# Layer-0 attention pipeline: Scalar-engine ordering around the per-chunk statistics and xT evacuation

A Trainium2 kernel in raw Bass, reviewed for correctness before it was run.

## The reference

~~~python
import numpy as np
import jax
import jax.numpy as jnp
def _softmax(x, axis=-1):
    return jax.nn.softmax(x, axis=axis)
def _gelu(x):
    return jax.nn.gelu(x, approximate=True)
def _silu(x):
    return jax.nn.silu(x)
def _sigmoid(x):
    return jax.nn.sigmoid(x)
def _layernorm(x, axis=-1, eps=1e-5):
    m = jnp.mean(x, axis=axis, keepdims=True)
    v = jnp.var(x, axis=axis, keepdims=True)
    return (x - m) / jnp.sqrt(v + eps)
def _scatter_add(tgt, idx, src, axis=0):
    return tgt.at[idx].add(src)
def _segment_sum(src, seg, n):
    return jax.ops.segment_sum(src, seg, n)
kernel_name = 'mk_conv_preact_d2_conv_nhwc128_1a0757'
def setup_inputs(seed: int = 0):
    np.random.seed(seed)
    _w = jnp.asarray
    def _rec_inputs():
        import jax
        import jax.numpy as jnp
        _gk = jax.random.key(seed)
        x = -0.000125 + 0.9999 * jax.random.normal(jax.random.fold_in(_gk, 1), (16, 128, 128, 128), jnp.float32)
        return x
    x = _rec_inputs()
    def _L0_conv_setup():
        import jax, jax.numpy as jnp
        import numpy as np
        HEADS = 4
        DIM_HEAD = 32
        LN_EPS = 1e-05
        def _linear_attention(x, w_qkv, w_out, b_out, g_ln, b_ln):
            b, H, W, c = x.shape
            n = H * W
            scale = DIM_HEAD ** (-0.5)
            qkv = jnp.einsum('bxyc,cf->bxyf', x, w_qkv)
            q, k, v = jnp.split(qkv, 3, axis=-1)
            def to_bhdn(t):
                t = t.reshape(b, n, HEADS, DIM_HEAD)
                return jnp.transpose(t, (0, 2, 3, 1))
            q, k, v = (to_bhdn(q), to_bhdn(k), to_bhdn(v))
            q = jax.nn.softmax(q, axis=-2) * scale
            k = jax.nn.softmax(k, axis=-1)
            context = jnp.einsum('bhdn,bhen->bhde', k, v)
            out = jnp.einsum('bhde,bhdn->bhen', context, q)
            out = jnp.transpose(out, (0, 3, 1, 2)).reshape(b, H, W, HEADS * DIM_HEAD)
            out = jnp.einsum('bxyf,fc->bxyc', out, w_out) + b_out
            mean = jnp.mean(out, axis=-1, keepdims=True)
            var = jnp.mean(jnp.square(out - mean), axis=-1, keepdims=True)
            return (out - mean) / jnp.sqrt(var + LN_EPS) * g_ln + b_ln
        key = jax.random.key(seed)
        ks = jax.random.split(key, 3)
        b, H, W, c = (16, 128, 128, 128)
        hidden = HEADS * DIM_HEAD
        x = jax.random.normal(ks[0], (b, H, W, c), dtype=jnp.float32)
        w_qkv = jax.random.normal(ks[1], (c, 3 * hidden), dtype=jnp.float32) * (1.0 / np.sqrt(c))
        w_out = jax.random.normal(ks[2], (hidden, c), dtype=jnp.float32) * (1.0 / np.sqrt(hidden))
        b_out = jnp.zeros((c,), dtype=jnp.float32)
        g_ln = jnp.ones((1, 1, 1, c), dtype=jnp.float32)
        b_ln = jnp.zeros((1, 1, 1, c), dtype=jnp.float32)
        return {'x': x, 'w_qkv': w_qkv, 'w_out': w_out, 'b_out': b_out, 'g_ln': g_ln, 'b_ln': b_ln}
    _L0_conv_all = _L0_conv_setup()
    _L0_conv_in = {k: v for k, v in _L0_conv_all.items() if k in ('w_qkv', 'w_out', 'b_out', 'g_ln', 'b_ln', )}
    del _L0_conv_all
    def _L1_conv_setup():
        import jax, jax.numpy as jnp
        import numpy as np
        EPS = 1e-06
        def kernel_to_freq_2d(kernel, H, W):
            C, kh, kw = kernel.shape
            th = (jnp.arange(kh) - kh // 2) % H
            tw = (jnp.arange(kw) - kw // 2) % W
            TH, TW = jnp.meshgrid(th, tw, indexing='ij')
            padded = jnp.zeros((C, H, W), dtype=kernel.dtype).at[:, TH, TW].set(kernel)
            return jnp.fft.fft2(padded, axes=(1, 2))
        def heinsen_scan_log(log_coeffs, log_values):
            def op(left, right):
                la, lb = left
                ra, rb = right
                return (la + ra, jnp.logaddexp(ra + lb, rb))
            _, log_h = jax.lax.associative_scan(op, (log_coeffs, log_values), axis=0)
            return log_h
        key = jax.random.key(seed)
        ks = jax.random.split(key, 7)
        B, H, W, C, k = (4, 128, 128, 128, 7)
        fan_in = k * k
        x = jax.random.normal(ks[0], (B, H, W, C), dtype=jnp.float32)
        A_kernel = jax.random.normal(ks[1], (C, k, k), dtype=jnp.float32) / np.sqrt(fan_in)
        B_kernel = jax.random.normal(ks[2], (C, k, k), dtype=jnp.float32) / np.sqrt(fan_in)
        gate_A_kernel = jax.random.normal(ks[3], (C, k, k), dtype=jnp.float32) * 0.02
        gate_B_kernel = jax.random.normal(ks[4], (C, k, k), dtype=jnp.float32) * 0.02
        W_out = jax.random.normal(ks[5], (C, C), dtype=jnp.float32) / np.sqrt(C)
        b_out = jnp.zeros((C,), dtype=jnp.float32)
        return dict(x=x, A_kernel=A_kernel, B_kernel=B_kernel, gate_A_kernel=gate_A_kernel, gate_B_kernel=gate_B_kernel, W_out=W_out, b_out=b_out, T=8)
    _L1_conv_all = _L1_conv_setup()
    _L1_conv_in = {k: v for k, v in _L1_conv_all.items() if k in ('A_kernel', 'B_kernel', 'gate_A_kernel', 'gate_B_kernel', 'W_out', 'b_out', )}
    del _L1_conv_all
    return {
        "x": x,
        "L0_conv_w_qkv": _L0_conv_in["w_qkv"],
        "L0_conv_w_out": _L0_conv_in["w_out"],
        "L0_conv_b_out": _L0_conv_in["b_out"],
        "L0_conv_g_ln": _L0_conv_in["g_ln"],
        "L0_conv_b_ln": _L0_conv_in["b_ln"],
        "L1_conv_A_kernel": _L1_conv_in["A_kernel"],
        "L1_conv_B_kernel": _L1_conv_in["B_kernel"],
        "L1_conv_gate_A_kernel": _L1_conv_in["gate_A_kernel"],
        "L1_conv_gate_B_kernel": _L1_conv_in["gate_B_kernel"],
        "L1_conv_W_out": _L1_conv_in["W_out"],
        "L1_conv_b_out": _L1_conv_in["b_out"],
    }
def reference(x, L0_conv_w_qkv, L0_conv_w_out, L0_conv_b_out, L0_conv_g_ln, L0_conv_b_ln, L1_conv_A_kernel, L1_conv_B_kernel, L1_conv_gate_A_kernel, L1_conv_gate_B_kernel, L1_conv_W_out, L1_conv_b_out):
    import jax
    import jax.numpy as jnp
    def _L0_conv_ref(x, w_qkv, w_out, b_out, g_ln, b_ln):
        import jax, jax.numpy as jnp
        import numpy as np
        HEADS = 4
        DIM_HEAD = 32
        LN_EPS = 1e-05
        def _linear_attention(x, w_qkv, w_out, b_out, g_ln, b_ln):
            b, H, W, c = x.shape
            n = H * W
            scale = DIM_HEAD ** (-0.5)
            qkv = jnp.einsum('bxyc,cf->bxyf', x, w_qkv)
            q, k, v = jnp.split(qkv, 3, axis=-1)
            def to_bhdn(t):
                t = t.reshape(b, n, HEADS, DIM_HEAD)
                return jnp.transpose(t, (0, 2, 3, 1))
            q, k, v = (to_bhdn(q), to_bhdn(k), to_bhdn(v))
            q = jax.nn.softmax(q, axis=-2) * scale
            k = jax.nn.softmax(k, axis=-1)
            context = jnp.einsum('bhdn,bhen->bhde', k, v)
            out = jnp.einsum('bhde,bhdn->bhen', context, q)
            out = jnp.transpose(out, (0, 3, 1, 2)).reshape(b, H, W, HEADS * DIM_HEAD)
            out = jnp.einsum('bxyf,fc->bxyc', out, w_out) + b_out
            mean = jnp.mean(out, axis=-1, keepdims=True)
            var = jnp.mean(jnp.square(out - mean), axis=-1, keepdims=True)
            return (out - mean) / jnp.sqrt(var + LN_EPS) * g_ln + b_ln
        return _linear_attention(x, w_qkv, w_out, b_out, g_ln, b_ln)
    def _L1_conv_ref(x, A_kernel, B_kernel, gate_A_kernel, gate_B_kernel, W_out, b_out, T):
        import jax, jax.numpy as jnp
        import numpy as np
        EPS = 1e-06
        def kernel_to_freq_2d(kernel, H, W):
            C, kh, kw = kernel.shape
            th = (jnp.arange(kh) - kh // 2) % H
            tw = (jnp.arange(kw) - kw // 2) % W
            TH, TW = jnp.meshgrid(th, tw, indexing='ij')
            padded = jnp.zeros((C, H, W), dtype=kernel.dtype).at[:, TH, TW].set(kernel)
            return jnp.fft.fft2(padded, axes=(1, 2))
        def heinsen_scan_log(log_coeffs, log_values):
            def op(left, right):
                la, lb = left
                ra, rb = right
                return (la + ra, jnp.logaddexp(ra + lb, rb))
            _, log_h = jax.lax.associative_scan(op, (log_coeffs, log_values), axis=0)
            return log_h
        B, H, W, C = x.shape
        def ifft_real(z_bhwc):
            return jnp.fft.ifft2(z_bhwc.transpose(0, 3, 1, 2), axes=(2, 3)).real.transpose(0, 2, 3, 1)
        A_f = kernel_to_freq_2d(A_kernel, H, W).transpose(1, 2, 0)
        B_f = kernel_to_freq_2d(B_kernel, H, W).transpose(1, 2, 0)
        gA_f = kernel_to_freq_2d(gate_A_kernel, H, W).transpose(1, 2, 0)
        gB_f = kernel_to_freq_2d(gate_B_kernel, H, W).transpose(1, 2, 0)
        x_f = jnp.fft.fft2(x.transpose(0, 3, 1, 2), axes=(2, 3)).transpose(0, 2, 3, 1)
        gate_A = jax.nn.sigmoid(ifft_real(gA_f[None] * x_f))
        gate_B = jax.nn.sigmoid(ifft_real(gB_f[None] * x_f))
        a_spatial = ifft_real(jnp.broadcast_to(A_f[None], (B, H, W, C)))
        b_spatial = ifft_real(B_f[None] * x_f)
        a_t = a_spatial * gate_A
        b_t = b_spatial * gate_B
        gate_seq = jnp.tile(a_t[None], (T, 1, 1, 1, 1))
        h_tilde_seq = jnp.tile(b_t[None], (T, 1, 1, 1, 1))
        log_z = -jax.nn.softplus(-gate_seq)
        log_coeffs = -jax.nn.softplus(gate_seq)
        log_values = log_z + jnp.log(jax.nn.softplus(h_tilde_seq) + EPS)
        log_h = heinsen_scan_log(log_coeffs, log_values)
        h_final = jnp.exp(log_h[-1])
        return h_final @ W_out + b_out
    def _gn(v, G=32, eps=1e-5):
        B_, H_, W_, C_ = v.shape
        g = v.reshape(B_, H_, W_, G, C_ // G)
        m = jnp.mean(g, axis=(1, 2, 4), keepdims=True)
        s = jnp.var(g, axis=(1, 2, 4), keepdims=True)
        return ((g - m) / jnp.sqrt(s + eps)).reshape(v.shape)
    def _ln_c(v, eps=1e-6):
        m = jnp.mean(v, axis=-1, keepdims=True)
        s = jnp.var(v, axis=-1, keepdims=True)
        return (v - m) / jnp.sqrt(s + eps)
    def _ln_t(v, eps=1e-5):
        m = jnp.mean(v, axis=-1, keepdims=True)
        s = jnp.var(v, axis=-1, keepdims=True)
        return (v - m) / jnp.sqrt(s + eps)
    def _to_tokens(v):
        B_, H_, W_, C_ = v.shape
        return v.reshape(B_, H_ * W_, C_)
    def _from_tokens(t, like):
        return t.reshape(like.shape)
    x = x + _L0_conv_ref(_gn(x), L0_conv_w_qkv, L0_conv_w_out, L0_conv_b_out, L0_conv_g_ln, L0_conv_b_ln)
    x = x + _L1_conv_ref(_gn(x), L1_conv_A_kernel, L1_conv_B_kernel, L1_conv_gate_A_kernel, L1_conv_gate_B_kernel, L1_conv_W_out, L1_conv_b_out, 8)
    return x
_drawn_inputs = setup_inputs
def setup_inputs(seed=0):
    import zlib
    import numpy as np
    out = dict(_drawn_inputs(seed))
    spreads = {'L0_conv_b_out': (0.0, 0.1),
     'L0_conv_g_ln': (1.0, 0.2),
     'L0_conv_b_ln': (0.0, 0.1),
     'L1_conv_b_out': (0.0, 0.1)}
    factors = {'L1_conv_A_kernel': 8.0, 'L1_conv_gate_A_kernel': 8.0, 'L1_conv_gate_B_kernel': 4.47}
    for name, (base, spread) in spreads.items():
        noise = np.random.default_rng([zlib.crc32(name.encode()), seed]).standard_normal(out[name].shape)
        drawn = base * np.exp(spread * noise) if base else spread * noise
        out[name] = jnp.asarray(drawn.astype(out[name].dtype))
    for name, factor in factors.items():
        out[name] = (out[name] * factor).astype(out[name].dtype)
    return out
~~~

## The kernel before

This version failed with a data race:

~~~text
RaceCondition: Single-core race (core 0)
WRITE(junk) without proper synchronization with prior op WRITE(junk) which is Activation instruction #177, but this WRITE is only synchronized with Activation instructions through #176.
Prior Instruction I-9479 : ACT Activation wait:S[b_queries]>=0 out=[dt.float32@junk_set:[[1024, 128], [1, 1024]], dt.float32@part_sums_set+16:[[32, 128], [1, 1]]] in=[dt.float32@psR0_set:[[1024, 128], [1, 1024]], 0, 1, 0] func=ActivationFunctionType.Square 
Current Instruction I-9483 : ACT Activation wait:S[b_queries]>=0 out=[dt.float32@junk_set:[[1024, 128], [1, 1024]], dt.float32@part_sums_set+17:[[32, 128], [1, 1]]] in=[dt.float32@psR1_set:[[1024, 128], [1, 1024]], 0, 1, 0] func=ActivationFunctionType.Square 
~~~

Parts that the change does not touch are left out, as marked.

~~~python
from contextlib import ExitStack
import numpy as np
import concourse.bass as bass
from concourse import mybir
F32 = mybir.dt.float32
BF16 = mybir.dt.bfloat16
ALU = mybir.AluOpType
ACT = mybir.ActivationFunctionType
AX = mybir.AxisListType
P = 128
IMGS, HT, WD, C = 16, 128, 128, 128
N = HT * WD
HEADS, DH = 4, 32
GROUP = 4
GN_EPS, LN_EPS, H_EPS = 1e-5, 1e-5, 1e-6
KS = 7
TAPS = KS * KS
STEPS = 8
EXP_MAX = 30.0
A_FREE = 1.0 - 0.5 ** STEPS
TPC = 8
CT = TPC * P
NCH = N // CT
ROWS_CH = CT // WD
BR, BC_ = 16, 8
NP_, NQ = HT // BR, WD // BC_
PADL = 3
QUADS = [(0, 0, 0, 0), (0, 1, 0, 2), (1, 0, 10, 0), (1, 1, 10, 2)]
QSIZE = [(BR - r0) * (BC_ - c0) for _, _, r0, c0 in QUADS]
QBASE = [0, 4 * QSIZE[0], 0, 4 * QSIZE[2]]
WIDE = 4 * (QSIZE[0] + QSIZE[1])
NARROW = 4 * (QSIZE[2] + QSIZE[3])
NARROW_K = 6 * BC_
CB = 4
NBLK = C // CB
TC = 2
TRING = 4
GCH = 16
NGRP = C // GCH
BPG = GCH // CB
ZI, ZJ = 2 * BR + 5, 2 * BC_ + 5
# ... lines 42 to 49 left out
def build(nc, x, w_qkv, w_out0, b_out0, g_ln, b_ln, kB, kGB, kA, kGA, w_out1, b_out1,
          ident_d, group_d, head_d, sel_d, out):
    x1_d = nc.dram_tensor("x1_scratch", (IMGS, NQ + 1, HT, BC_, C), F32).ap()
    wide_d = nc.dram_tensor("toeplitz_wide", (C // TC, P, TC * WIDE), BF16).ap()
    narrow_d = nc.dram_tensor("toeplitz_narrow", (C // TC, NARROW_K, TC * NARROW), BF16).ap()
    norm_d = nc.dram_tensor("norm_rows", (IMGS, 2, C), F32).ap()
    with ExitStack() as whole:
        def keep(name, shape, dt=F32):
            return whole.enter_context(nc.sbuf_tensor(name, shape, dt))
# ... lines 59 to 77 left out
def setup(nc, kB, kGB, ident_d, group_d, sel_d, b_ln, wide_d, narrow_d, ident, group, bln_col):
    NB = BR * 2 + 6 * 2
    BANKS = 4
    TPG = GCH // TC
    with ExitStack() as ctx:
        sb = lambda n, s, d=F32: ctx.enter_context(nc.sbuf_tensor(n, s, d))
        ps = lambda n, s, d=F32: ctx.enter_context(nc.psum_tensor(n, s, d))
        sem = lambda n: ctx.enter_context(nc.semaphore(n))
# ... lines 86 to 98 left out
        NCONST = 6
# ... lines 100 to 175 left out
def layer0(nc, x, w_qkv, w_out0, b_out0, g_ln, head_d, x1_d, ident, group, sums2):
    CHUNKS = IMGS * NCH
    W1 = C + 1
    BK = 96
    STORES = 16 * (TPC + 1)
    with ExitStack() as ctx:
        sb = lambda n, s, d=F32: ctx.enter_context(nc.sbuf_tensor(n, s, d))
        ps = lambda n, s, d=F32: ctx.enter_context(nc.psum_tensor(n, s, d))
        sem = lambda n: ctx.enter_context(nc.semaphore(n))
# ... lines 185 to 215 left out
        M = sb("M", [P, C])
# ... lines 217 to 243 left out
        t_ready = sem("b_xT_turned")
        t_taken = sem("b_xT_taken")
        s_red = sem("b_sums_reduced")
        s_stat = sem("b_grouped")
# ... lines 248 to 286 left out
        NCONST = 5
# ... lines 288 to 299 left out
                image(img, NCH)
            image(IMGS, 3)
        def indices(img, n):
            return (img + 2) * NCH + n, (img + 1) * NCH + n, img * NCH + n
        def x_chunk(img, n):
            return x[img].rearrange("(n p t) c -> n p t c", p=P, t=TPC)[n]
        @block.sync
        def _(sp):
            for dst, src in ((wqkv[:], w_qkv), (head[:], head_d), (wo[:], w_out0),
                             (brow[:], b_out0.partition_broadcast(P)),
                             (grow[:], g_ln.partition_broadcast(P))):
                sp.dma_start(dst, src).then_inc(s_const, 16)
            def load_a(img, n):
                sp.dma_start(xa[n % 2][:], x_chunk(img, n)).then_inc(s_xa[n % 2], 16)
            def image(img, steps):
                for n in range(steps):
                    ga, gb, gc = indices(img, n)
                    if live(img, gb):
                        sp.wait_ge(ctx_done, upto(gb - 1))
                        sp.dma_start(xb[n % 2][:], x_chunk(img + 1, n)).then_inc(s_xb[n % 2], 16)
                    if live(img, ga + 1):
                        sp.wait_ge(t_ready, upto(ga))
                        load_a(img + 2 + (n + 1) // NCH, (n + 1) % NCH)
                    if live(img, gc + 1):
                        k = (n + 1) % 4
                        if not isinstance(img, int) or gc + 1 >= 4:
                            sp.wait_ge(s_store[k], img * (STORES * NCH // 4) + (n + 1) // 4 * STORES)
                        sp.wait_ge(g_done, upto(gc - 2))
                        sp.dma_start(xc[k][:, :, 0:C], x_chunk(img + (n + 1) // NCH, (n + 1) % NCH)
                                     ).then_inc(s_xc[k], 16)
                    if live(img, gc - 2):
                        m, k = (n - 2) % NCH, (n - 2) % 4
                        sp.wait_ge(s_x1, gc - 1)
                        at = img if n >= 2 else img - 1
                        rows = x1_d[at, :, ROWS_CH * m:ROWS_CH * (m + 1)].rearrange("q h j c -> h q j c")
                        cut = TPC - PADL
                        for t in range(TPC):
                            to = rows[:, 0:NQ, PADL + t] if t < cut else rows[:, 1:NQ + 1, t - cut]
                            sp.dma_start(to, xc[k][:, t, 0:C]).then_inc(s_store[k], 16)
                        sp.dma_start(rows[:, 0, 0:PADL], xc[k][15:P:16, cut:, 0:C]).then_inc(s_store[k], 16)
            load_a(0, 0)
            all_images(sp, image)
            for k in range(4):
                sp.wait_ge(s_store[k], STORES * CHUNKS // 4)
        @block.tensor
        def _(pe):
            pe.wait_ge(s_const, 16 * NCONST)
            pe.wait_ge(s_chain, 14)
            def buffer(n, turn):
                return psR[(n + turn) % 2]
            def turn_q(img, n, gb):
                m = (n - 2) % NCH
                pe.wait_ge(s_qn, gb - 1)
                pe.wait_ge(q_subbed, upto(gb))
                out = buffer(n, 0)
                for t in range(TPC):
                    mm = nc.tensor.transpose(out[:, t * P:(t + 1) * P], q[m % 2][:, t, :], ident[:])
                mm.then_inc(qt_ready, 1)
            def gram_of(img, n, gc):
                m = (n - 3) % NCH
                pe.wait_ge(s_x1, gc - 2)
                if m == 0:
                    pe.wait_ge(g_taken, img)
                v = xc[m % 4]
                for t in range(TPC):
                    mm = nc.tensor.matmul(psG[:, 0:W1], v[:, t, 0:C], v[:, t, :],
                                          start=(m == 0 and t == 0), stop=(m == NCH - 1 and t == TPC - 1))
                mm.then_inc(g_done, 1)
            def turn_ek(n, ga, gb):
                pe.wait_ge(k_exped, gb)
                pe.wait_ge(t_taken, upto(ga))
                out = buffer(n, 1)
                for t in range(TPC):
                    mm = nc.tensor.transpose(out[:, t * P:(t + 1) * P], ekT[:, t * P:(t + 1) * P], ident[:])
                mm.then_inc(e_ready, 1)
            def context(img, n, gb):
                m = (n - 1) % NCH
                k, owner = m % 2, img + 1 if n else img
                pe.wait_ge(ek_ready, gb)
                pe.wait_ge(s_xb[k], owner * (8 * NCH) + m // 2 * 16 + 16)
                pe.wait_ge(acc_done, upto(gb - 1))
                for t in range(TPC):
                    mm = nc.tensor.matmul(psC[:, 0:C], ek[:, t, :], xb[k][:, t, :],
                                          start=(t == 0), stop=(t == TPC - 1))
                mm.then_inc(ctx_done, 1)
            def keys(img, n, ga, gb):
                if n == 0:
                    pe.wait_ge(s_wk, img + 2)
                pe.wait_ge(qt_taken, upto(gb - 1))
                pe.wait_ge(q_subbed, upto(gb))
                pe.wait_ge(t_taken, gb + 1)
                out = buffer(n, 2)
                for hf in range(2):
                    mm = nc.tensor.matmul(out[:, hf * 512:(hf + 1) * 512], wqk[:, C:2 * C],
                                          xT[n][:, hf * 512:(hf + 1) * 512], start=True, stop=True)
                mm.then_inc(k_ready, 1)
            def queries(img, n, gb):
                if n == 0:
                    pe.wait_ge(s_wq, img + 2)
                pe.wait_ge(ek_ready, upto(gb))
                out = buffer(n, 3)
                for hf in range(2):
                    nc.tensor.matmul(out[:, hf * 512:(hf + 1) * 512].rearrange("p (t d) -> p t d", d=P),
                                     ones[:], bk[:].to_broadcast([BK, 4, P]), start=True, stop=False)
                    for t in range(4 * hf, 4 * hf + 4):
                        mm = nc.tensor.matmul(out[:, t * P:(t + 1) * P], xT[n][:, t * P:(t + 1) * P],
                                              wqk[:, 0:C], start=False, stop=(t % 4 == 3))
                mm.then_inc(q_ready, 1)
            def project(img, n, gc):
                m = (n - 1) % NCH
                if m == 0:
                    pe.wait_ge(s_mready, img + 1)
                pe.wait_ge(qt_taken, gc)
                pe.wait_ge(s_y, upto(gc - 1))
                for t in range(TPC):
                    mm = nc.tensor.matmul(psO[:, t * C:(t + 1) * C], qT[m][:, t * P:(t + 1) * P], M[:],
                                          start=True, stop=True)
                mm.then_inc(o_ready, 1)
            def turn_x(img, n, ga, gb):
                k = n % 2
                pe.wait_ge(s_xa[k], (img + 2) * (8 * NCH) + n // 2 * 16 + 16)
                pe.wait_ge(k_exped, upto(gb + 1))
                pe.wait_ge(t_taken, upto(ga - 1))
                out = buffer(n, 4)
                for t in range(TPC):
                    mm = nc.tensor.transpose(out[:, t * P:(t + 1) * P], xa[k][:, t, :], ident[:])
                mm.then_inc(t_ready, 1)
            def image(img, steps):
                for n in range(steps):
                    ga, gb, gc = indices(img, n)
                    if live(img, gb - 2):
                        turn_q(img, n, gb)
                    if n == 1 and image_live(img):
                        pe.wait_ge(s_m, img * 7 + 6)
                        nc.tensor.matmul(psC[:, 384:512], ctxT[:], wo[:], start=True, stop=True).then_inc(s_m, 1)
                    if live(img, gc - 3):
                        gram_of(img, n, gc)
                    if n == 0 and image_live(img + 1):
                        pe.wait_ge(s_red, img + 2)
                        nc.tensor.matmul(psC[:, 128:130], group[:], sums1[:], start=True, stop=True
                                         ).then_inc(s_stat, 1)
                    if live(img, gb - 1):
                        turn_ek(n, ga, gb)
                        if n == 0:
                            context(img, n, gb)
                    if live(img, gb):
                        if n == 0:
                            pe.wait_ge(s_shb, img + 2)
                            nc.tensor.matmul(psC[0:BK, 256:256 + P], shb[:], wqkv[:, 0:C], start=True, stop=True
                                             ).then_inc(s_tq, 1)
                        keys(img, n, ga, gb)
                    if live(img, gb - 1) and n:
                        context(img, n, gb)
                    if live(img, gb):
                        queries(img, n, gb)
                    if n == 0 and image_live(img):
                        pe.wait_ge(s_m, img * 7 + 2)
                        nc.tensor.transpose(psC[:, 128:256], accn[:], ident[:]).then_inc(s_m, 1)
                    if live(img, gc - 1):
                        project(img, n, gc)
                    if n == 0 and image_live(img):
                        pe.wait_ge(s_m, img * 7 + 4)
                        nc.tensor.matmul(psC[:, 256:384], wqkv[:, 2 * C:3 * C], ctxg[:], start=True, stop=True
                                         ).then_inc(s_m, 1)
                    if live(img, ga):
                        turn_x(img, n, ga, gb)
            all_images(pe, image)
        @block.scalar
        def _(act):
            def image(img, steps):
                for n in range(steps):
                    ga, gb, gc = indices(img, n)
                    if live(img, gb - 2):
                        act.wait_ge(qt_ready, gb - 1)
                        act.wait_ge(o_ready, upto(gc - 1))
                        nc.scalar.copy(qT[(n - 2) % NCH][:], psR[n % 2][:]).then_inc(qt_taken, 1)
                    if live(img, gb - 1):
                        act.wait_ge(e_ready, gb)
                        act.wait_ge(ctx_done, upto(gb - 1))
                        nc.scalar.copy(ek[:].rearrange("p t c -> p (t c)"), psR[(n + 1) % 2][:]).then_inc(ek_ready, 1)
                        act.wait_ge(q_subbed, gb)
                        v = q[(n - 1) % 2]
                        nc.scalar.activation(v[:], v[:], ACT.Exp).then_inc(s_qexp, 1)
                    if live(img, gb):
                        act.wait_ge(s_nmax, gb + 1)
                        act.wait_ge(e_ready, upto(gb))
                        nc.scalar.activation(ekT[:], psR[n % 2][:], ACT.Exp, bias=nmax[:, n + 1:n + 2],
                                             accum_out=ksum_c[:, n:n + 1]).then_inc(k_exped, 1)
                        nc.scalar.activation(corr[:, n:n + 1], nmax[:, n:n + 1], ACT.Exp, bias=nmax[:, n + 1:n + 2],
                                             scale=-1.0).then_inc(s_corr, 1)
                    if n == 0 and image_live(img):
                        act.wait_ge(s_m, img * 7 + 3)
                        nc.scalar.activation(ctxg[:], psC[:, 128:256], ACT.Identity, bias=norm_old[:, 1:2],
                                             scale=norm_old[:, 0:1]).then_inc(s_m, 1)
                    if live(img, gc - 1):
                        act.wait_ge(o_ready, gc)
                        act.wait_ge(s_vsum, upto(gc - 1))
                        nc.scalar.activation(sqo[:].rearrange("p t c -> p (t c)"), psO[:], ACT.Square
                                             ).then_inc(s_sqo, 1)
                    if live(img, ga):
                        act.wait_ge(t_ready, ga + 1)
                        act.wait_ge(q_ready, upto(gb + 1))
                        if image_live(img + 1):
                            act.wait_ge(s_red, img + 2)
                        src = psR[n % 2][:]
                        nc.scalar.activation(junk[:], src, ACT.Square, accum_out=part_sums[:, 1, n:n + 1])
                        nc.scalar.activation(xT[n][:], src, ACT.Identity, accum_out=part_sums[:, 0, n:n + 1]
                                             ).then_inc(t_taken, 1)
            all_images(act, image)
        @block.vector
        def _(dve):
            t = Tally(dve, s_chain)
            t.then(nc.vector.memset(ones[:], 1.0 / 32))
            t.then(nc.vector.memset(acc[:], 0.0))
            t.then(nc.vector.memset(nmax[:, 0:1], 3.0e38))
            t.then(nc.vector.memset(ksum[:, 0:1], 0.0))
            for k in range(4):
                t.then(nc.vector.memset(xc[k][:, :, C:W1], 1.0))
            dve.wait_ge(s_const, 16 * NCONST)
            t.then(nc.vector.tensor_reduce(mean_w[:, 0:1], wo[:], AX.X, ALU.add))
            t.then(nc.vector.tensor_reduce(mean_w[:, 1:2], brow[:], AX.X, ALU.add))
            t.then(nc.vector.tensor_scalar(mean_w[:], mean_w[:], 1.0 / C, None, ALU.mult))
            t.then(nc.vector.tensor_scalar(wo[:], wo[:], mean_w[:, 0:1], None, ALU.subtract))
            t.then(nc.vector.tensor_scalar(brow[:], brow[:], mean_w[:, 1:2], 1.0 / HEADS, ALU.subtract, ALU.mult))
            t.then(nc.vector.tensor_scalar(grow[:], grow[:], float(np.sqrt(C)), None, ALU.mult))
            def row_sums(img, n, gc):
                dve.wait_ge(s_sqo, gc - 1)
                nc.vector.tensor_reduce(vsum[:, n % 2, :], sqo[:], AX.X, ALU.add).then_inc(s_vsum, 1)
            def scale_rows(n, gc):
                dve.wait_ge(s_rstd, gc - 1)
                dve.wait_ge(s_x1, upto(gc - 2))
                rs = rstd[:, n % 2, :].unsqueeze(2).to_broadcast([P, TPC, C])
                nc.vector.tensor_tensor(y[:], psO[:].rearrange("p (t c) -> p t c", c=C), rs, ALU.mult
                                        ).then_inc(s_y, 1)
            def reduce_sums(gb):
                dve.wait_ge(t_taken, gb + NCH)
                nc.vector.tensor_reduce(sums1[:], part_sums[:], AX.X, ALU.add).then_inc(s_red, 1)
            def norm_weights(img, gb):
                base = (img + 1) * 5
                dve.wait_ge(s_stat, img + 2)
                nc.vector.tensor_copy(stat[:], psC[:, 128:130]).then_inc(s_st, 1)
                dve.wait_ge(s_st, base + 1)
                nc.vector.tensor_tensor(var[:], stat[:, 0:1], stat[:, 0:1], ALU.mult).then_inc(s_st, 1)
                dve.wait_ge(s_st, base + 2)
                nc.vector.tensor_tensor(var[:], stat[:, 1:2], var[:], ALU.subtract).then_inc(s_st, 1)
                dve.wait_ge(s_st, base + 3)
                nc.vector.tensor_scalar(var[:], var[:], 0.0, GN_EPS, ALU.max, ALU.add).then_inc(s_st, 1)
                dve.wait_ge(s_pow, img + 2)
                nc.vector.scalar_tensor_tensor(norm[:, 1:2], stat[:, 0:1], -1.0, norm[:, 0:1],
                                               ALU.mult, ALU.mult).then_inc(s_st, 1)
                dve.wait_ge(q_ready, gb)
                nc.vector.tensor_scalar(wqk[:], wqkv[:, 0:2 * C], norm[:, 0:1], None, ALU.mult).then_inc(s_wk, 1)
                dve.wait_ge(s_st, base + 5)
                nc.vector.tensor_copy(shb[:], norm[:, 1:2].to_broadcast([C, BK])).then_inc(s_shb, 1)
            def split_bias(img):
                base = (img + 1) * 5
                mid, low = slice(32, 64), slice(64, 96)
                dve.wait_ge(s_tq, img + 2)
                nc.vector.tensor_copy(tq[:], psC[0:BK, 256:256 + P]).then_inc(s_split, 1)
                dve.wait_ge(s_split, base + 1)
                nc.vector.tensor_copy(bk[:, 0, :], tq[:]).then_inc(s_split, 1)
                dve.wait_ge(s_split, base + 2)
                nc.vector.tensor_tensor(tq[mid], tq[mid], bk[mid, 0, :], ALU.subtract)
                nc.vector.tensor_tensor(tq[low], tq[low], bk[low, 0, :], ALU.subtract).then_inc(s_split, 1)
                dve.wait_ge(s_split, base + 3)
                nc.vector.tensor_copy(bk[mid, 0, :], tq[mid])
                nc.vector.tensor_copy(bk[low, 0, :], tq[low]).then_inc(s_split, 1)
                dve.wait_ge(s_split, base + 4)
                nc.vector.tensor_tensor(tq[low], tq[low], bk[low, 0, :], ALU.subtract).then_inc(s_split, 1)
                dve.wait_ge(s_split, base + 5)
                nc.vector.tensor_copy(bk[low, 0, :], tq[low]).then_inc(s_wq, 1)
            def add_up(n, gb):
                m = (n - 1) % NCH
                dve.wait_ge(ctx_done, gb)
                dve.wait_ge(s_corr, gb)
                dve.wait_ge(acc_done, upto(gb - 1))
                nc.vector.scalar_tensor_tensor(ksum[:, m + 1:m + 2], ksum[:, m:m + 1], corr[:, m:m + 1],
                                               ksum_c[:, m:m + 1], ALU.mult, ALU.add)
                nc.vector.scalar_tensor_tensor(acc[:], acc[:], corr[:, m:m + 1], psC[:, 0:C],
                                               ALU.mult, ALU.add).then_inc(acc_done, 1)
            def mean_context(img, gb):
                dve.wait_ge(acc_done, gb)
                nc.vector.reciprocal(rk[:], ksum[:, NCH:NCH + 1]).then_inc(s_m, 1)
                dve.wait_ge(s_m, img * 7 + 1)
                nc.vector.tensor_scalar(accn[:], acc[:], rk[:], None, ALU.mult).then_inc(s_m, 1)
            def max_k(n, gb):
                dve.wait_ge(k_ready, gb + 1)
                nc.vector.tensor_reduce(nmax_c[:, n:n + 1], psR[n % 2][:], AX.X, ALU.max, negate=True
                                        ).then_inc(s_nmc, 1)
                dve.wait_ge(s_nmc, gb + 1)
                dve.wait_ge(s_nmax, gb)
                nc.vector.tensor_tensor(nmax[:, n + 1:n + 2], nmax[:, n:n + 1], nmax_c[:, n:n + 1],
                                        ALU.min).then_inc(s_nmax, 1)
            def sum_q(n, gb):
                m = (n - 1) % 2
                dve.wait_ge(s_qexp, gb)
                qv = q[m][:].rearrange("p t (h d) -> p (t h) d", d=DH)
                nc.vector.tensor_reduce(qsum[:, m, :], qv, AX.X, ALU.add).then_inc(s_qsum, 1)
                dve.wait_ge(s_qsum, gb)
                nc.vector.reciprocal(qinv[:, m, :], qsum[:, m, :]).then_inc(s_qinv, 1)
            def centre_q(n, gb):
                dve.wait_ge(q_ready, gb + 1)
                v = psR[(n + 1) % 2][:].rearrange("p (h d) -> p h d", d=DH)
                nc.vector.tensor_reduce(qmax[:, n % 2, :], v, AX.X, ALU.max).then_inc(s_qmax, 1)
                dve.wait_ge(s_qmax, gb + 1)
                dve.wait_ge(qt_ready, upto(gb - 1))
                qv = q[n % 2][:].rearrange("p t (h d) -> p (t h) d", d=DH)
                mx = qmax[:, n % 2, :].unsqueeze(2).to_broadcast([P, TPC * HEADS, DH])
                nc.vector.tensor_tensor(qv, v, mx, ALU.subtract).then_inc(q_subbed, 1)
            def take_gram(img, gc):
                dve.wait_ge(g_done, gc - 2)
                nc.vector.tensor_copy(gsum[:, 0:1], psG[:, C:W1])
                nc.vector.tensor_tensor(gram[:], psG[:, 0:C], ident[:], ALU.mult).then_inc(s_gram, 1)
                dve.wait_ge(s_gram, img * 2 - 1)
                nc.vector.tensor_reduce(gsum[:, 1:2], gram[:], AX.X, ALU.add).then_inc(s_gram, 1)
                dve.wait_ge(s_gram, img * 2)
                at = slice(img - 1, img) if isinstance(img, int) else bass.ds(img - 1, 1)
                nc.vector.tensor_copy(sums2[:, :, at].squeeze(2), gsum[:]).then_inc(g_taken, 1)
            def image(img, steps):
                for n in range(steps):
                    ga, gb, gc = indices(img, n)
                    if live(img, gc - 2):
                        row_sums(img, n, gc)
                    if n == 0 and image_live(img):
                        nc.vector.tensor_copy(norm_old[:], norm[:])
                    if n == 0 and image_live(img + 1):
                        reduce_sums(gb)
                    if n == 1 and image_live(img):
                        dve.wait_ge(s_m, img * 7 + 5)
                        nc.vector.tensor_tensor(ctxT[:], psC[:, 256:384], head[:], ALU.mult).then_inc(s_m, 1)
                    if live(img, gc - 2):
                        scale_rows(n, gc)
                    if n == 1 and image_live(img):
                        dve.wait_ge(s_m, img * 7 + 7)
                        dve.wait_ge(o_ready, img * NCH)
                        nc.vector.tensor_tensor(M[:], psC[:, 384:512], brow[:], ALU.add).then_inc(s_mready, 1)
                    if n == 2 and image_live(img - 1):
                        take_gram(img, gc)
                    if n == 0 and image_live(img + 1):
                        norm_weights(img, gb)
                    if n == 0 and live(img, gb - 1):
                        add_up(n, gb)
                        mean_context(img, gb)
                    if n == 0 and image_live(img + 1):
                        split_bias(img)
                    if live(img, gb):
                        max_k(n, gb)
                    if live(img, gb - 1):
                        sum_q(n, gb)
                        if n:
                            add_up(n, gb)
                    if live(img, gb):
                        centre_q(n, gb)
            all_images(dve, image)
        @block.gpsimd
        def _(pool):
            nc.gpsimd.memset(half[:], -0.5).then_inc(s_fill, 1)
            nc.gpsimd.memset(ceps[:], C * LN_EPS).then_inc(s_fill, 1)
            pool.wait_ge(s_fill, 2)
            def image(img, steps):
                for n in range(steps):
                    ga, gb, gc = indices(img, n)
                    if live(img, gc - 2):
                        pool.wait_ge(s_vsum, gc - 1)
                        nc.gpsimd.tensor_tensor(rstd[:, n % 2, :], vsum[:, n % 2, :], ceps[:], ALU.add
                                                ).then_inc(s_rstd1, 1)
                        pool.wait_ge(s_rstd1, gc - 1)
                        nc.gpsimd.tensor_tensor(rstd[:, n % 2, :], rstd[:, n % 2, :], half[:], ALU.pow
                                                ).then_inc(s_rstd, 1)
                    if n == 0 and image_live(img + 1):
                        pool.wait_ge(s_st, (img + 1) * 5 + 4)
                        nc.gpsimd.tensor_tensor(norm[:, 0:1], var[:], half[:, 0:1], ALU.pow).then_inc(s_pow, 1)
                    if live(img, gc - 2):
                        m, owner = (n - 2) % NCH, img if n >= 2 else img - 1
                        pool.wait_ge(s_y, gc - 1)
                        nc.gpsimd.tensor_tensor(y[:], y[:], grow[:].unsqueeze(1).to_broadcast([P, TPC, C]), ALU.mult
                                                ).then_inc(s_yg, 1)
                        pool.wait_ge(s_yg, gc - 1)
                        pool.wait_ge(s_xc[m % 4], owner * (4 * NCH) + m // 4 * 16 + 16)
                        v = xc[m % 4][:, :, 0:C]
                        nc.gpsimd.tensor_tensor(v, v, y[:], ALU.add).then_inc(s_x1, 1)
                    if live(img, gb - 1):
                        pool.wait_ge(s_qinv, gb)
                        k = (n - 1) % 2
                        qv = q[k][:].rearrange("p t (h d) -> p (t h) d", d=DH)
                        iv = qinv[:, k, :].unsqueeze(2).to_broadcast([P, TPC * HEADS, DH])
                        nc.gpsimd.tensor_tensor(qv, qv, iv, ALU.mult).then_inc(s_qn, 1)
            all_images(pool, image)
def corner_block(nc, kA, kGA, x1_d, norm_d, ident, group, bln_col, sums2, scale2, shift2, corner):
    HW_ = KS - 1
    WIN = 2 * HW_ + 1
    LO, HI = HW_ * WIN, (HW_ + 1) * WIN
    PIECES = [(0, 15, 5, 3), (3, 16, 0, 3), (6, 0, 3, 5), (11, 1, 0, 2)]
    with ExitStack() as ctx:
        sb = lambda n, s, d=F32: ctx.enter_context(nc.sbuf_tensor(n, s, d))
        ps = lambda n, s, d=F32: ctx.enter_context(nc.psum_tensor(n, s, d))
        sem = lambda n: ctx.enter_context(nc.semaphore(n))
        tok = sb("tok", [P, 2, 2, C])
        win = sb("win", [C, WIN, WIN, IMGS])
        gate = sb("gate", [C, KS, KS, IMGS])
        a = sb("a", [C, KS, KS, IMGS])
# ... lines 701 to 829 left out
def layer1(nc, w_out1, b_out1, b_ln, x1_d, wide_d, narrow_d, norm_d, ident, corner, out):
    HQ = [(0, 8), (8, 8)]
    NST = 2 * NP_
    MB = (NQ + 1) * NP_
    RES = 4
    RING = 4
    STG = 4
    with ExitStack() as ctx:
        sb = lambda n, s, d=F32: ctx.enter_context(nc.sbuf_tensor(n, s, d))
        ps = lambda n, s, d=F32: ctx.enter_context(nc.psum_tensor(n, s, d))
        sem = lambda n: ctx.enter_context(nc.semaphore(n))
# ... lines 841 to 890 left out
        FIX = {HT - 3 + y - (NP_ - 1) * BR if y < 3 else y - 3: (NP_ - 1 if y < 3 else 0, y) for y in range(KS)}
# ... lines 892 to 898 left out
        NPART = [len(stage_parts(0, pr, 0, 8)) for pr in range(NP_)]
        LANDED = [16 * sum(NPART[z // 2] for z in range(st % STG, st + 1, STG)) for st in range(NST)]
        CW = CB // 2
# ... lines 902 to 1192 left out
def kernel(x, L0_conv_w_qkv, L0_conv_w_out, L0_conv_b_out, L0_conv_g_ln, L0_conv_b_ln, L1_conv_A_kernel,
# ... lines 1194 to 1211 left out
    args = [nc.dram_tensor("in_" + k, a.shape, mybir.dt.from_np(a.dtype), kind="ExternalInput").ap()
            for k, a in arrays.items()]
    out = nc.dram_tensor("out", (IMGS, HT, WD, C), F32, kind="ExternalOutput").ap()
# ... lines 1215 to 1218 left out
~~~

## The change

Layer 0 streams 256 token chunks through five engines with hand-placed semaphores. For each chunk the Scalar engine reads the transposed x from PSUM twice: a Square pass whose elementwise result goes to a scratch tile, with row sums kept in `part_sums`, and an Identity pass that fills `xT`. The change adds one wait on the Scalar engine's own `t_taken` count before this pair. Each chunk's scratch write is then ordered after the previous chunk's, which is the pair of writes the race detector reported.

~~~diff
--- before.py
+++ after.py
@@ -496,8 +496,9 @@
                         act.wait_ge(s_vsum, upto(gc - 1))
                         nc.scalar.activation(sqo[:].rearrange("p t c -> p (t c)"), psO[:], ACT.Square
                                              ).then_inc(s_sqo, 1)
                     if live(img, ga):
+                        act.wait_ge(t_taken, ga)
                         act.wait_ge(t_ready, ga + 1)
                         act.wait_ge(q_ready, upto(gb + 1))
                         if image_live(img + 1):
                             act.wait_ge(s_red, img + 2)
~~~

## The check

The check is the build for the chip, then a run in the instruction-level simulator with its race detector on. The run must end, and the outputs must be finite and agree with the reference within bounds. The ways it can end:

A. it passes
B. a data race: two accesses to the same memory (SBUF, PSUM or DRAM) that nothing orders, a PSUM bank conflict among them
C. a semaphore race: a wait that different increments can meet, or an increment or clear that is not ordered with a wait and can change what the wait sees
D. deadlock or hang: instructions wait on each other for ever, whether the build finds the cycle, the simulator stops, or the run times out
E. NaN or inf turns up in an output or on the way
F. wrong values: finite, but they differ from the reference by more than the check allows
G. a read of memory that was never written or still holds another tile's data, or an access out of bounds
H. the build refuses the kernel: no space, an operand or instruction that the hardware rules do not allow, or a check of the builder such as low-precision accumulation
I. the chip stops the program with an error

## The review, before the run

**The reported pair.** `junk` is one buffer, written by the Square of each chunk's pair and read by nobody. Previously, in the first pass, the Scalar engine's only ordering at step `ga` came through `t_ready`. In that pass the only wait on Scalar work in the `turn_x` behind it was `t_taken >= upto(ga - 1)`, which is chunk ga-2. The Square of chunk ga-1 was therefore not covered in the first pass, as reported for `part_sums` columns +16 and +17 (n = 0 and 1 of the first pass).

`t_taken` is incremented once per live `ga`, by the Identity directly after that Square. `act.wait_ge(t_taken, ga)` needs ga increments, so Identity ga-1 has completed. The earlier Square on the same in-order engine has completed with it. The report's wording, "synchronized … through #176", suggests ordering is tracked as a prefix of the engine's stream.

**Counts and deadlock.** At ga = 0 the wait is for 0, a form the report already shows as legal (`>=0`). At ga = 255 it needs 255 of the final 256. Only the Scalar engine increments `t_taken`, in order. The awaited instruction is earlier in its own stream, so no new cycle can form. In the dynamic loop `ga` has the same form as the bare `gb` in existing Scalar waits.

**Other Scalar buffers.**
- `ekT`: `e_ready >= gb` covers the transpose of the previous chunk.
- `ek`: `ctx_done >= gb-1` covers the previous context matmul.
- `sqo`: `s_vsum >= gc-1` covers the previous reduction.
- `qT`: `o_ready >= gc-1` covers chunk gc-2, the previous user of that slot sixteen chunks back.
- `part_sums`: `s_red >= img+2` holds back the next image until `reduce_sums`, which waits for `t_taken >= gb+16`.
- `xT[n]`: `q_ready >= gb+1` covers both keys and queries.
- `ctxg` and `norm_old` are carried by the seven increments of `s_m` per image.

**psR alternation.** Five turns per step alternate two buffers without a break across steps. Each writer waits for the previous reader: `q_subbed`, `t_taken`, `qt_taken`, `ek_ready`, `k_exped`. The edges also hold. At gb = 0, queries overwrite psR[1] from chunk 15. `turn_ek` is absent there, but the stat matmul's `s_red >= 1` implies `t_taken >= 16`. In the drain, the last `turn_q` follows a context that waited for `ek_ready`.

**Vector and GpSimd same-engine hazards.**
- `var` and `stat` use five `s_st` increments per image.
- `tq` and `bk` use five `s_split` increments, then `s_wq`.
- `ksum` and `acc` are ordered by `acc_done`.
- `qmax`, `qsum` and `qinv` return through PE and `qt_ready`.
- `rstd` uses `s_rstd1` and then the Vector engine's `s_y`; `gsum` and `gram` use two `s_gram` increments per image.

**DMA.** `xa`, `xb` and `xc` have one semaphore per slot. Nine stores of 16 per chunk match STORES = 144, and four slots make the `(n + 1) // 4` count exact.

**Least trusted place.** `psC` is one 2 KiB bank split into column regions. The regions are ordered by column, not by bank. At n = 0 of image 0 or later, the Vector engine may copy `psC[:, 128:130]` while PE's context writes `psC[:, 0:C]`. `add_up` may read `psC[:, 0:C]` while PE writes the shift product into `psC[0:BK, 256:256 + P]`.

At n = 1 the add into `M` reads columns 384:512 and is unordered with that step's context. The Trainium skill's PSUM page says two engines on one bank and quadrant collide even at disjoint columns. A detector that reasons by bank would stop here. The reported race is stated in exact access patterns, and every true byte overlap in `psC` is ordered. For example, queries' `s_wq` wait precedes the rewrite of columns 256:384.

**Numerics.** The change adds no arithmetic. Variance from E[x²] minus mean² is safe for near-zero-mean input and is clamped at 0. The running key maximum keeps exponents at or below 0.

**Not visible.** The bodies of `corner_block` and `layer1` are left out. The previous run stopped at step 1 of layer 0, so it gave no evidence about anything later.

Chances: A 0.77, B 0.13, C 0.02, D 0.02, E 0.01, F 0.03, G 0.01, H 0.01, I 0.00.

Forecast: A.

## The result

The version failed with a data race.

~~~text
PsumBankConflict: PSUM bank conflict (core 0): PE WRITE(psCtx) and the earlier DVE READ(psCtx) both use PSUM bank 6, partitions 0-31, and nothing orders them: the earlier instruction is DVE instruction #351 and engine PE is only synchronized with DVE instructions through #350. Two engines may not access one 2048-byte PSUM bank within the same 32-partition quadrant at the same time, reads included and whether or not their bytes overlap (here partitions 0-127 on DVE and 0-127 on PE): the bank is one single-ported RAM per partition and the hardware does not arbitrate. On trn2 the NEFF runs to completion and NRT reports TRAINIUM_NC_ERROR_TYPE_PSUM_COLLISION (NRT_EXEC_COMPLETED_WITH_ERR, code 1004), a colliding read can return corrupted data and a colliding Activation or DVE write is mostly dropped; measured for every pairing of a PE write, an Activation read or write and a DVE read or write in one block, clean across quadrants and across banks. Order the two with a semaphore wait, or put them on different banks. (neuron-cc's scheduler fences such pairs, in a pass concourse does not run; Tile serializes the accesses to each PSUM bank.)
Prior Instruction I-11630 : DVE TensorCopy wait:S[b_grouped]>=2 out=[dt.float32@stat1_set:[[2, 128], [1, 2]]] in=[dt.float32@psCtx_set+128:[[512, 128], [1, 2]]]  update:S[b_stat_steps]++1
Current Instruction I-4174 :  PE Matmult wait:S[b_acc_done]>=15 out=[dt.float32@psCtx_set:[[512, 128], [1, 128]]] in=[dt.float32@xb1_set:[[1024, 128], [1, 128]], dt.float32@ek_set:[[1024, 128], [1, 128]]] start_tensor_calc=True stop_tensor_calc=False tile_size=(128, 128) tile_position=(0, 0) 
~~~

## The repair

A later version passed the same check. Against the failing version:

~~~diff
--- before.py
+++ after.py
@@ -372,18 +372,22 @@
                 for t in range(TPC):
                     mm = nc.tensor.transpose(out[:, t * P:(t + 1) * P], ekT[:, t * P:(t + 1) * P], ident[:])
                 mm.then_inc(e_ready, 1)
             def context(img, n, gb):
                 m = (n - 1) % NCH
                 k, owner = m % 2, img + 1 if n else img
                 pe.wait_ge(ek_ready, gb)
                 pe.wait_ge(s_xb[k], owner * (8 * NCH) + m // 2 * 16 + 16)
                 pe.wait_ge(acc_done, upto(gb - 1))
+                if n == 0 and image_live(img + 1):
+                    pe.wait_ge(s_st, (img + 1) * 5 + 1)
+                if n == 1 and image_live(img):
+                    pe.wait_ge(s_mready, img + 1)
                 for t in range(TPC):
                     mm = nc.tensor.matmul(psC[:, 0:C], ek[:, t, :], xb[k][:, t, :],
                                           start=(t == 0), stop=(t == TPC - 1))
                 mm.then_inc(ctx_done, 1)
             def keys(img, n, ga, gb):
                 if n == 0:
                     pe.wait_ge(s_wk, img + 2)
                 pe.wait_ge(qt_taken, upto(gb - 1))
                 pe.wait_ge(q_subbed, upto(gb))
@@ -430,27 +434,29 @@
                     if live(img, gb - 2):
                         turn_q(img, n, gb)
                     if n == 1 and image_live(img):
                         pe.wait_ge(s_m, img * 7 + 6)
                         nc.tensor.matmul(psC[:, 384:512], ctxT[:], wo[:], start=True, stop=True).then_inc(s_m, 1)
                     if live(img, gc - 3):
                         gram_of(img, n, gc)
                     if n == 0 and image_live(img + 1):
                         pe.wait_ge(s_red, img + 2)
+                        pe.wait_ge(acc_done, upto(gb - 1))
                         nc.tensor.matmul(psC[:, 128:130], group[:], sums1[:], start=True, stop=True
                                          ).then_inc(s_stat, 1)
                     if live(img, gb - 1):
                         turn_ek(n, ga, gb)
                         if n == 0:
                             context(img, n, gb)
                     if live(img, gb):
                         if n == 0:
                             pe.wait_ge(s_shb, img + 2)
+                            pe.wait_ge(acc_done, upto(gb))
                             nc.tensor.matmul(psC[0:BK, 256:256 + P], shb[:], wqkv[:, 0:C], start=True, stop=True
                                              ).then_inc(s_tq, 1)
                         keys(img, n, ga, gb)
                     if live(img, gb - 1) and n:
                         context(img, n, gb)
                     if live(img, gb):
                         queries(img, n, gb)
                     if n == 0 and image_live(img):
                         pe.wait_ge(s_m, img * 7 + 2)
~~~

## Which parts matter

Each of these was run through the same check:

- only the part of the repair at lines 381 to 381 (from `for t in range(TPC):`) of the failing version: failed with a data race ("PsumBankConflict: PSUM bank conflict (core 0): DVE READ(psCtx) and the earlier PE WRITE(psCtx) both use PSUM bank 6, partitions 0-31, and nothing orders them: the earlier instruction is PE instruction #3292 and engine DVE is only synchronized with PE instructions through #3291. Two engines may not access one 2048-byte PSUM bank within the same 32-partition quadrant at the same time, reads included and whether or not their bytes overlap (here partitions 0-95 on PE and 0-127 on DVE): the bank is one single-ported RAM per partition and the hardware does not")
- only the part of the repair at lines 439 to 439 (from `nc.tensor.matmul(psC[:, 128:130], group[:], sums1[:], start=True, stop`) of the failing version: failed with a data race, as before
- only the part of the repair at lines 448 to 448 (from `nc.tensor.matmul(psC[0:BK, 256:256 + P], shb[:], wqkv[:, 0:C], start=T`) of the failing version: failed with a data race, as before
- the repair without its part at lines 381 to 381 (from `for t in range(TPC):`) of the failing version: failed with a data race, as before
- the repair without its part at lines 439 to 439 (from `nc.tensor.matmul(psC[:, 128:130], group[:], sums1[:], start=True, stop`) of the failing version: passed the check
- the repair without its part at lines 448 to 448 (from `nc.tensor.matmul(psC[0:BK, 256:256 + P], shb[:], wqkv[:, 0:C], start=T`) of the failing version: failed with a data race ("PsumBankConflict: PSUM bank conflict (core 0): DVE READ(psCtx) and the earlier PE WRITE(psCtx) both use PSUM bank 6, partitions 0-31, and nothing orders them: the earlier instruction is PE instruction #3292 and engine DVE is only synchronized with PE instructions through #3291. Two engines may not access one 2048-byte PSUM bank within the same 32-partition quadrant at the same time, reads included and whether or not their bytes overlap (here partitions 0-95 on PE and 0-127 on DVE): the bank is one single-ported RAM per partition and the hardware does not")

## Why

**The fault.** `psC` is one PSUM bank. The message gives it 512 fp32 columns in bank 6, and the code cuts it into column regions, among them the context product in `psC[:, 0:C]`, the group statistics in `psC[:, 128:130]`, the shift product in `psC[0:BK, 256:256 + P]`, and the product for `M` in `psC[:, 384:512]`. The semaphores order accesses to the same columns. They do not order every pair from two engines within the bank.

**The reported pair.** The DVE copy waits for `b_grouped >= 2`. That is `dve.wait_ge(s_stat, img + 2)` with img = 0. The matmul waits for `b_acc_done >= 15` and reads `xb1`. That fits `context` at img = 0, n = 0, where gb = 16 and m = 15.

On PE at that step, the code order is the statistics matmul (which increments `s_stat`), then `turn_ek`, then `context`. `context` waits for `ek_ready`, `s_xb` and `acc_done`. The first two come from ACT and DMA. The third counts the `add_up` of an earlier step.

On DVE the order is `reduce_sums`, then `nc.vector.tensor_copy(stat[:], psC[:, 128:130])` in `norm_weights`, then `add_up`. PE's last tie to DVE is `pe.wait_ge(s_red, img + 2)`, which covers `reduce_sums`, the DVE instruction just before the copy. This matches "synchronized with DVE instructions through #350" against an earlier instruction #351. No wait in `context` covers the copy. At img = -1 the same copy is harmless, because `live(img, gb - 1)` has index -1, so no `context` runs at that step, and PE's `s_shb` wait before the shift product covers the copy.

**A second pair behind it.** With only the waits in `context`, the check stopped on a DVE read against an earlier PE write on partitions 0-95. That extent is `BK = 96`, the shift product. It stands directly after `context` on PE at n = 0. `add_up` waits for `ctx_done`, which covers `context` but not the matmul after it.

**What the repair does.**
- In `context`, `pe.wait_ge(s_st, (img + 1) * 5 + 1)` holds PE until the statistics copy, the first of five `s_st` increments per image, has completed. Without the `context` part the check failed as before, so that part is needed.
- `pe.wait_ge(acc_done, upto(gb))` before the shift product holds it until this step's `add_up` has read the bank. Without it the check failed on the second pair, so it is needed.
- `pe.wait_ge(acc_done, upto(gb - 1))` before the statistics matmul is not needed: the repair without it passed. The existing `s_red` wait already covers it, because `reduce_sums` follows the previous step's `add_up` on DVE.

The two needed parts are real completion waits, so they remove the overlap rather than hide it. They close no cycle. On DVE, the statistics copy and `shb` both come before `add_up`, and of PE's work at that step `add_up` needs only what comes up to `context`.

**Relation to the change.** `act.wait_ge(t_taken, ga)` cured the reported `junk` race: the run got past it, and the repair, which keeps it, passed. It has no part in the bank conflict. That was already in the code, and the earlier stop came before it.

**Not settled.** The `context` part of the repair holds two waits that were only run together. By reading, `pe.wait_ge(s_mready, img + 1)` is also needed: at n = 1 the add into `M` reads columns 384:512, and nothing else in `context` waits for it. A version without just that wait was not run. Nor was a version with only the two needed parts reduced to their n = 0 waits.

## On a chip

It can do harm on a chip if the accesses overlap in time: the Trainium skill's PSUM page says two engines in one bank and quadrant collide even on disjoint columns, the run ends with status 1004, and a colliding read mostly returns wrong data. Here that read feeds the group-norm statistics or the running context. Whether the timing on a chip makes either pair overlap was not run.

## The review in hindsight

The review named the cause and chose another letter. Under "Least trusted place" it described both pairs that the runs reported, plus the pair at n = 1, and it stated the bank-and-quadrant rule.

The step that went wrong is "The reported race is stated in exact access patterns, and every true byte overlap in `psC` is ordered." It inferred how the detector treats PSUM from one message about `junk`, where two writes hit the same bytes. Such a message cannot show whether disjoint columns of a bank are accepted. Having noted that "A detector that reasons by bank would stop here", the review still gave B only 0.13.

The cited rule should have been the test. By it, `pe.wait_ge(acc_done, upto(gb - 1))` in `context` does not cover the same step's `stat` copy, and `add_up`'s `dve.wait_ge(ctx_done, gb)` does not cover the shift product after it. Both are visible in the printed lines.

The reading of the added `t_taken` wait was right, as was the remark that the earlier run said nothing about later code.

## What to carry to other kernels

When several small results share one PSUM bank, check every pair of accesses from different engines to that bank and quadrant, reads included, and not only those whose columns overlap. For each pair, find the wait that covers the exact instruction: a wait on the last producer does not cover the next write that the same engine makes into the bank. After one reported race is fixed, look for others further along, since the first stop hides them.
